# A change to a kernel

A Trainium2 kernel in Tile for eight cores. Each change is traced through the code before it is run; then its result is given, and at the end why.

## The inputs

From the reference program:

~~~python
kernel_name = 'mk_adaln_d1_jaxref_r4_0c9ad8'
~~~

The reference program's inputs, by name, type and shape, before any split over the cores:

~~~text
L0_attn_X_embed: bfloat16 [2, 4096, 256]
L0_attn_Wq: bfloat16 [256, 256]
L0_attn_bq: bfloat16 [256]
L0_attn_Wk: bfloat16 [256, 256]
L0_attn_bk: bfloat16 [256]
L0_attn_Wv: bfloat16 [256, 256]
L0_attn_bv: bfloat16 [256]
L0_attn_Wo: bfloat16 [256, 256]
L0_attn_bo: bfloat16 [256]
L0_ffn_Wg: bfloat16 [256, 8]
L0_ffn_bg: bfloat16 [8]
L0_ffn_W1: bfloat16 [8, 256, 512]
L0_ffn_b1: bfloat16 [8, 512]
L0_ffn_W2: bfloat16 [8, 512, 256]
L0_ffn_b2: bfloat16 [8, 256]
L0_ffn_gamma: bfloat16 [256]
L0_ffn_beta: bfloat16 [256]
L0_c: bfloat16 [2, 256]
L0_wmod: bfloat16 [256, 1536]
~~~

## The kernel

This version passes the check below.

~~~python
import math
import concourse.bass as bass
import concourse.tile as tile
from concourse import mybir
from concourse.masks import make_identity
F32 = mybir.dt.float32
BF16 = mybir.dt.bfloat16
I16 = mybir.dt.int16
ALU = mybir.AluOpType
ACTF = mybir.ActivationFunctionType
AX = mybir.AxisListType
PSUM = bass.MemoryType.PSUM
P = 128
D = 256
NB = 4
BT = 256
NG = 16
NE = 8
FF = 512
SLOTS_PER_BLOCK, SIDE = 76, 44
SCALE = 1.0 / 256.0
SHIFT = 40.0
LOG2E = 1.4426950408889634
QMUL = SCALE * 128.0 * LOG2E
ESC = math.log(2.0) / 128.0
SLOTS = (3, 2)
EXP_A = 0.33188182
EXP_B = 0.66855135 / 0.33188182
YBIAS = 128.0 * (127.0 + math.log2(EXP_A))
LN_EPS = 1e-5
Z_LEAST, Z_MOST = 1e-25, 1e30
ORDERED = {mybir.EngineType.PE, mybir.EngineType.DVE, mybir.EngineType.Activation, mybir.EngineType.Pool}
GROUPS = [list(range(8))]
def input_shard_spec():
    return {
        "L0_attn_X_embed": ("core_a", ("core_b", "hbm"), None),
        "L0_c": ("core_a", None),
    }
def kernel(tc: tile.TileContext, ins: dict, outs: list) -> None:
    nc = tc.nc
    with (
        tc.tile_pool(name="const", bufs=1) as cp,
        tc.tile_pool(name="blk", bufs=2) as bp,
        tc.tile_pool(name="ework", bufs=4) as ep,
        tc.tile_pool(name="work", bufs=1) as wp,
        tc.tile_pool(name="small", bufs=4) as sp,
        tc.tile_pool(name="dram", bufs=2, space=bass.MemoryType.DRAM) as dp,
        tc.tile_pool(name="psS", bufs=1, space=PSUM) as psS,
        tc.tile_pool(name="psR", bufs=1, space=PSUM) as psR,
        tc.tile_pool(name="psM", bufs=2, space=PSUM) as psM,
        nc.allow_low_precision("bf16 operands"),
        nc.allow_non_contiguous_dma("small parameter loads"),
    ):
        _body(tc, nc, ins, outs, cp, bp, ep, wp, sp, dp, psS, psR, psM)
def _body(tc, nc, ins, outs, cp, bp, ep, wp, sp, dp, psS, psR, psM):
    X = ins["L0_attn_X_embed"]
    state = {"alone": True, "n": 0}
    def view(t, shape):
        v = t[0 : shape[0], 0 : math.prod(shape[1:])]
        return v if len(shape) == 2 else v.rearrange("p (a b) -> p a b", a=shape[1])
    def score_tile():
        n = SLOTS[state["n"] % 2]
        state["n"] += 1
        return psS.tile([P, n * 512], F32, name=f"sc{n}", tag=f"sc{n}"), n
    def unit():
        return psM.tile([P, 512], F32, name="unit", tag="unit")
    def mps(shape, dt=F32):
        t = unit()[:]
        return view(t if dt == F32 else t.bitcast(dt), shape)
    x_sb = cp.tile([P, 8, D], BF16, name="x_sb")
    xv = X.rearrange("a (t p) d -> p (a t) d", p=P)
    c_col = cp.tile([P, 2], BF16, name="c_col")
    nc.scalar.dma_start(out=c_col[:], in_=ins["L0_c"].rearrange("o (k p) -> p (o k)", p=P))
    nc.sync.dma_start(out=x_sb[:, 0:2], in_=xv[:, 0:2])
    wmod = cp.tile([P, 2, 6 * D], BF16, name="wmod")
    wmv = ins["L0_wmod"].rearrange("(k p) m -> p k m", p=P)
    nc.scalar.dma_start(out=wmod[:, :, 0 : 2 * D], in_=wmv[:, :, 0 : 2 * D])
    def load_w(name, m, eng):
        t = cp.tile([P, 2, m], BF16, name=name)
        eng.dma_start(out=t[:], in_=ins[name].rearrange("(k p) m -> p k m", p=P))
        return t
    def load_col(name, eng):
        t = cp.tile([P, 2], BF16, name=name + "_col")
        eng.dma_start(out=t[:], in_=ins[name].rearrange("(k p) -> p k", p=P))
        f = cp.tile([P, 2], F32, name=name + "_f")
        nc.scalar.copy(f[:], t[:])
        return f
    wk = load_w("L0_attn_Wk", D, nc.sync)
    wq = load_w("L0_attn_Wq", D, nc.sync)
    bk_f = load_col("L0_attn_bk", nc.sync)
    bq_f = load_col("L0_attn_bq", nc.scalar)
    bv_f = load_col("L0_attn_bv", nc.sync)
    wv = load_w("L0_attn_Wv", D, nc.scalar)
    nc.scalar.dma_start(out=wmod[:, :, 2 * D :], in_=wmv[:, :, 2 * D :])
    mhalf = cp.tile([P, 2], F32, name="mhalf")
    nc.gpsimd.memset(mhalf[:], -0.5)
    ident = cp.tile([P, P], BF16, name="ident")
    make_identity(nc, ident[:])
    ones_rf = cp.tile([1, P], F32, name="ones_rf")
    nc.vector.memset(ones_rf[:], 1.0)
    ones_cf = cp.tile([P, 1], F32, name="ones_cf")
    nc.vector.memset(ones_cf[:], 1.0)
    qTs = [cp.tile([P, 8, BT], BF16, name=f"qT{i}") for i in range(2)]
    kTs = [cp.tile([P, NG, BT], BF16, name=f"kT{i}") for i in range(2)]
    nc.vector.memset(kTs[0][:], 0.0)
    nc.vector.memset(qTs[0][:], 0.0)
    wz = [cp.tile([P, 48], BF16, name=f"wz{i}") for i in range(6)]
    identf = cp.tile([P, P], F32, name="identf")
    gsum = cp.tile([P, 8], BF16, name="gsum")
    def more_constants():
        nc.gpsimd.tensor_copy(identf[:], ident[:])
        nc.vector.tensor_reduce(gsum[:], ident[:].rearrange("p (g x) -> p g x", x=16), AX.X, ALU.add)
        for t in wz:
            nc.gpsimd.memset(t[:], 0.0)
    s_col = cp.tile([P, 2], BF16, name="s_col")
    th = sp.tile([P, 2], F32, name="th")
    nc.scalar.activation(th[:], c_col[:], ACTF.Tanh, scale=0.5)
    nc.vector.tensor_scalar(th[:], th[:], 1.0, 0.5, ALU.add, ALU.mult)
    nc.vector.tensor_tensor(s_col[:], th[:], c_col[:], ALU.mult)
    def mod_cols(p0, name):
        t = cp.tile([P, 2, 2], F32, name=name)
        mp = mps([P, 2, 2])
        for n in range(2):
            for m in range(2):
                for k in range(2):
                    o = (p0 + n) * D + m * P
                    nc.tensor.matmul(
                        mp[:, n, m : m + 1], lhsT=wmod[:, k, o : o + P], rhs=s_col[:, k : k + 1],
                        start=k == 0, stop=k == 1,
                    )
        nc.vector.tensor_copy(t[:, 0], mp[:, 0])
        nc.vector.tensor_scalar(t[:, 1], mp[:, 1], 1.0, None, ALU.add)
        return t[:, 0], t[:, 1]
    sa, ca = mod_cols(0, "mod_a")
    late = {}
    def prep():
        kT0 = kTs[0]
        w1 = cp.tile([P, NE, 2, FF], BF16, name="w1")
        w2 = cp.tile([P, NE, 4, D], BF16, name="w2")
        w1v = ins["L0_ffn_W1"].rearrange("e (k p) f -> p e k f", p=P)
        w2v = ins["L0_ffn_W2"].rearrange("e (k p) d -> p e k d", p=P)
        wo = load_w("L0_attn_Wo", D, nc.sync)
        def bcast_row(name, n):
            t = cp.tile([P, n], BF16, name=name + "_bc")
            nc.gpsimd.dma_start(out=t[:], in_=ins[name][:].partition_broadcast(P))
            return t
        bo_bc = bcast_row("L0_attn_bo", D)
        bg_bc = bcast_row("L0_ffn_bg", NE)
        gam_bc = bcast_row("L0_ffn_gamma", D)
        bet_bc = bcast_row("L0_ffn_beta", D)
        yield 0
        late["wg"] = load_w("L0_ffn_Wg", NE, nc.sync)
        b2 = cp.tile([NE, D], BF16, name="b2")
        nc.sync.dma_start(out=b2[:], in_=ins["L0_ffn_b2"][:])
        b1_ld = cp.tile([NE, FF], BF16, name="b1_ld")
        nc.sync.dma_start(out=b1_ld[:], in_=ins["L0_ffn_b1"][:])
        nc.sync.dma_start(out=x_sb[:, 2:8], in_=xv[:, 2:8])
        for e in range(0, NE, 2):
            nc.gpsimd.tensor_copy(w1[:, e, 0, 0:1], kT0[:, NG - 1, 0:1])
            nc.gpsimd.tensor_copy(w2[:, e, 0, 0:1], kT0[:, NG - 1, 0:1])
            nc.sync.dma_start(out=w1[:, e : e + 2], in_=w1v[:, e : e + 2])
            nc.sync.dma_start(out=w2[:, e : e + 2], in_=w2v[:, e : e + 2])
        nc.gpsimd.memset(kTs[1][:], 0.0)
        nc.gpsimd.memset(qTs[1][:], 0.0)
        yield 0
        late["sb"], late["cb"] = mod_cols(3, "mod_b")
        yield 0
        gab = cp.tile([P, 2, D], F32, name="gab")
        gp = mps([P, 2, D])
        for n, part in enumerate((2, 5)):
            for k in range(2):
                nc.tensor.matmul(
                    gp[:, n], lhsT=s_col[:, k : k + 1].to_broadcast([P, P]),
                    rhs=wmod[:, k, part * D : (part + 1) * D], start=k == 0, stop=k == 1,
                )
        nc.vector.tensor_copy(gab[:], gp)
        yield 0
        gmag = wp.tile([P, 2, D], F32, name="gmag", bufs=1)
        gsgn = wp.tile([P, 2, D], F32, name="gsgn", bufs=1)
        nc.vector.tensor_scalar(gsgn[:], gab[:], 0.0, 2.0, ALU.is_ge, ALU.mult)
        nc.vector.tensor_scalar(gsgn[:], gsgn[:], -1.0, None, ALU.add)
        nc.vector.scalar_tensor_tensor(gmag[:], gab[:], -1.0, gab[:], ALU.mult, ALU.max)
        nc.vector.scalar_tensor_tensor(gab[:], gmag[:], 0.25, gsgn[:], ALU.max, ALU.mult)
        wo_g = cp.tile([P, 2, D], BF16, name="wo_g")
        for k in range(2):
            nc.gpsimd.tensor_tensor(wo_g[:, k], wo[:, k], gab[:, 0], ALU.mult)
        gbo = cp.tile([P, D], F32, name="gbo")
        nc.gpsimd.tensor_tensor(gbo[:], bo_bc[:], gab[:, 0], ALU.mult)
        ggam = cp.tile([P, D], F32, name="ggam")
        nc.gpsimd.tensor_tensor(ggam[:], gam_bc[:], gab[:, 1], ALU.mult)
        gbet = cp.tile([P, D], F32, name="gbet")
        nc.gpsimd.tensor_tensor(gbet[:], bet_bc[:], gab[:, 1], ALU.mult)
        bg_f = cp.tile([P, NE], F32, name="bg_f")
        nc.gpsimd.tensor_copy(bg_f[:], bg_bc[:])
        b1c = cp.tile([P, 4, NE], F32, name="b1c")
        late.update(w1=w1, w2=w2, b2=b2, wo_g=wo_g, gbo=gbo, ggam=ggam, gbet=gbet, bg_f=bg_f, b1c=b1c)
        yield 0
        tp = mps([P, 4, NE], BF16)
        for ft in range(4):
            nc.tensor.transpose(tp[:, ft], b1_ld[:, ft * P : (ft + 1) * P], ident[0:NE, 0:NE])
        nc.vector.tensor_copy(b1c[:], tp)
        yield 0
    def ln_stats(srcs, n2):
        mv = sp.tile([P, 2, 2], F32, name="mv" + n2)
        for t in range(2):
            st = sp.tile([P, 6], F32, name="st" + n2)
            nc.vector.bn_stats(st[:], srcs[t])
            nc.vector.bn_aggr(mv[:, t], st[:])
        rs = sp.tile([P, 2], F32, name="rs" + n2)
        ve = sp.tile([P, 2], F32, name="ve" + n2)
        nc.vector.tensor_scalar(ve[:], mv[:, :, 1], LN_EPS, None, ALU.add)
        nc.gpsimd.tensor_tensor(rs[:], ve[:], mhalf[:], ALU.pow)
        return mv, rs
    def to_feature_major(dst, src, sc, sh):
        tp = mps([P, 4, P], BF16)
        for k in range(2):
            for t in range(2):
                nc.tensor.transpose(tp[:, 2 * k + t], src[:, t, k * P : (k + 1) * P], ident[:])
        yield 1
        for k in range(2):
            src_k = tp[:, 2 * k : 2 * k + 2].rearrange("p a b -> p (a b)")
            if state["alone"] and k:
                nc.scalar.activation(dst[:, k], src_k, ACTF.Identity, bias=sh[:, k : k + 1], scale=sc[:, k : k + 1])
            else:
                nc.vector.tensor_scalar(dst[:, k], src_k, sc[:, k : k + 1], sh[:, k : k + 1], ALU.mult, ALU.add)
        yield 2
    blocks = [dict() for _ in range(NB)]
    def proj(j):
        b = blocks[j]
        xs = [x_sb[:, 2 * j + t] for t in range(2)]
        mv, rs = ln_stats(xs, "1")
        if j == 0:
            more_constants()
        yield 2
        yield 2
        xh = wp.tile([P, 2, D], BF16, name="xh")
        for t in range(2):
            nc.vector.tensor_scalar(xh[:, t], xs[t], mv[:, t, 0:1], rs[:, t : t + 1], ALU.subtract, ALU.mult)
        yield 2
        hT = bp.tile([P, 2, BT], BF16, name="hT")
        yield from to_feature_major(hT, xh, ca, sa)
        def project(wt, evac):
            pp = mps([P, 2, BT])
            for m in range(2):
                for k in range(2):
                    nc.tensor.matmul(pp[:, m], lhsT=wt[:, k, m * P : (m + 1) * P], rhs=hT[:, k], start=k == 0, stop=k == 1)
            yield 1
            for m in range(2):
                evac(m, pp[:, m])
            yield 0
        kT, qT = kTs[j % 2], qTs[j % 2]
        kd = dp.tile([P, 2, BT], BF16, name="kd")
        qd = dp.tile([P, 2, BT], BF16, name="qd")
        kn = wp.tile([P, 2, BT], BF16, name="kn", bufs=1)
        qn = wp.tile([P, 2, BT], BF16, name="qn", bufs=1)
        ksq = wp.tile([P, 2, BT], BF16, name="ksq", bufs=1)
        qsq = wp.tile([P, 2, BT], BF16, name="qsq", bufs=1)
        def evac_k(m, ps):
            if state["alone"] and m:
                nc.scalar.activation(kn[:, m], ps, ACTF.Identity, bias=bk_f[:, m : m + 1], scale=1.0)
            else:
                nc.vector.tensor_scalar(kn[:, m], ps, bk_f[:, m : m + 1], None, ALU.add)
            nc.sync.dma_start(out=kd[:, m], in_=kn[:, m])
        def evac_q(m, ps):
            nc.vector.tensor_scalar(qn[:, m], ps, bq_f[:, m : m + 1], QMUL, ALU.add, ALU.mult)
            (nc.scalar if state["alone"] else nc.sync).dma_start(out=qd[:, m], in_=qn[:, m])
        yield from project(wk, evac_k)
        yield from project(wq, evac_q)
        kdv = kd[:].rearrange("(g x) m l -> x m g l", x=16)
        qdv = qd[:].rearrange("(g x) m l -> x m g l", x=16)
        for i in range(2):
            for m in range(2):
                nc.sync.dma_start(out=kT[64 * i : 64 * i + 16, m * 8 : m * 8 + 8], in_=kdv[:, m])
            (nc.scalar if state["alone"] else nc.sync).dma_start(out=qT[64 * i : 64 * i + 16], in_=qdv[:, i])
        def norms():
            nc.vector.tensor_tensor(qsq[:], qn[:], qn[:], ALU.mult)
            nc.vector.tensor_tensor(ksq[:], kn[:], kn[:], ALU.mult)
            yield 2
            npm = mps([P, 64])
            for w, sq in enumerate((qsq, ksq)):
                for t in range(2):
                    for m in range(2):
                        o = w * 32 + t * 16 + m * 8
                        nc.tensor.matmul(npm[:, o : o + 8], lhsT=sq[:, m, t * P : (t + 1) * P], rhs=gsum[:], start=True, stop=True)
            yield 1
            qmx = sp.tile([P, 1], F32, name="qmx")
            nc.vector.tensor_reduce(qmx[:], npm[:, 0:32], AX.X, ALU.max)
            nb = bp.tile([P, 2 * NG], F32, name="nb")
            nc.vector.tensor_scalar(nb[:], npm[:, 32:64], -0.5 * ESC * QMUL, SHIFT, ALU.mult, ALU.add)
            yield 2
            qt = mps([1, P])
            nc.tensor.transpose(qt, qmx[:], identf[:])
            yield 1
            q1 = sp.tile([1, 1], F32, name="q1")
            nc.vector.tensor_reduce(q1[:], qt, AX.X, ALU.max)
            yield 2
            qb = mps([P, 1])
            nc.tensor.matmul(qb, lhsT=ones_rf[:], rhs=q1[:], start=True, stop=True)
            yield 1
            qbs = sp.tile([P, 1], F32, name="qbs")
            nc.vector.tensor_scalar(qbs[:], qb, -0.5 * ESC / QMUL, None, ALU.mult)
            nc.vector.tensor_scalar(nb[:], nb[:], qbs[:], None, ALU.add)
            nbd = bp.tile([P, 2 * NG], F32, name="nbd")
            nc.vector.tensor_scalar(nbd[:], nb[:], 1.0 / ESC, YBIAS, ALU.mult, ALU.add)
            b["nb"], b["nbd"], b["kT"], b["qT"] = nb, nbd, kT, qT
            yield 0
        def evac_v(m, ps):
            nc.vector.tensor_scalar(vT[:, m], ps, bv_f[:, m : m + 1], None, ALU.add)
        vT = bp.tile([P, 2, BT], BF16, name="vT")
        b["vT"] = vT
        if state["alone"]:
            yield from norms()
            yield from project(wv, evac_v)
        else:
            yield from project(wv, evac_v)
            yield from norms()
    def rsum(R, w, E, n, first, last):
        par, cbk = divmod(n, 2)
        for q in range(4):
            g = cbk * 8 + q * 2 + par
            i, s, o = g // 8, (g % 8) // 2, g % 2
            col = (s * 2 + i) * 512 + o * 256
            lo = 16 - 16 * par
            nc.tensor.matmul(
                R[32 * q : 32 * q + 32, cbk], lhsT=w[:, lo : lo + 32], rhs=E[:, col : col + 256],
                start=first and par == 0, stop=last and par == 1,
                tile_position=(0, 32 * q), skip_group_check=True,
            )
    def score(b, dst, bt, p):
        kT, qT = b["kT"], b["qT"]
        half, g = divmod(bt, NG)
        s, i = divmod(p, 2)
        nc.tensor.matmul(
            dst, lhsT=kT[64 * i : 64 * i + 64, g, half * P : (half + 1) * P],
            rhs=qT[64 * i : 64 * i + 64, 2 * s : 2 * s + 2].rearrange("p a b -> p (a b)"),
            start=True, stop=True, tile_position=(64 * i, 0),
        )
    pend = []
    ready = []
    okall = cp.tile([P, NB], F32, name="okall")
    def check_z(j, zall):
        ok = sp.tile([P, 32], F32, name="ok")
        nc.vector.tensor_scalar(ok[:], zall[:], Z_LEAST, None, ALU.is_ge)
        nc.vector.scalar_tensor_tensor(ok[:], zall[:], Z_MOST, ok[:], ALU.is_le, ALU.mult)
        nc.vector.tensor_reduce(okall[:, j : j + 1], ok[:], AX.X, ALU.min)
    def share_ok():
        okm = cp.tile([P, 8], F32, name="okm")
        oke = cp.tile([P, 8, 8], F32, name="oke")
        nc.vector.tensor_reduce(okm[:, 0:1], okall[:], AX.X, ALU.min)
        nc.vector.tensor_copy(okm[:, 1:8], okm[:, 0:1].to_broadcast([P, 7]))
        with tc.collective(replica_groups=GROUPS, shared_outs=[oke[:]], sems=1) as cc:
            (recv,) = cc.sems
            inc = cc.remote_dma_broadcast_einops(oke[:], okm[:], remote_sem=recv, repeat="R p f -> S p R f")
            cc.wait_inc(recv, inc, acquire=[oke[:]])
        return oke
    def count_ok(oke):
        okp = sp.tile([P, 1], F32, name="okp")
        nc.vector.tensor_reduce(okp[:], oke[:].rearrange("p a b -> p (a b)"), AX.X, ALU.min)
        cps = mps([1, 1])
        nc.tensor.matmul(cps, lhsT=okp[:], rhs=ones_cf[:], start=True, stop=True)
        cnt = cp.tile([1, 1], mybir.dt.int32, name="cnt")
        nc.vector.tensor_copy(cnt[:], cps)
        return cnt
    def attn_true_max(j):
        b = blocks[j]
        R = psR.tile([P, 2, BT], F32, name="R")
        b["R"] = R
        for bt in range(32):
            E = ep.tile([P, 4096], BF16, name="E", bufs=7)
            zp = sp.tile([P, 8], F32, name="zp", bufs=10)
            mx = sp.tile([P, 4], F32, name="mx")
            z1 = sp.tile([P, 1], F32, name="z1")
            for again in range(2):
                for c in range(8):
                    du = unit()
                    score(b, du[:], bt, c)
                    if not again:
                        if c == 0:
                            nc.vector.tensor_reduce(z1[:], du[:], AX.X, ALU.max)
                        else:
                            nc.vector.tensor_reduce(mx[:, 0:1], du[:], AX.X, ALU.max)
                            nc.vector.tensor_tensor(z1[:], z1[:], mx[:, 0:1], ALU.max)
                    else:
                        nc.scalar.activation(
                            E[:, c * 512 : (c + 1) * 512], du[:], ACTF.Exp, bias=mx[:, 1:2], scale=ESC,
                            accum_out=zp[:, 0:1] if c == 0 else zp[:, 1:2],
                        )
                        if c:
                            nc.vector.tensor_tensor(zp[:, 0:1], zp[:, 0:1], zp[:, 1:2], ALU.add)
                if not again:
                    nc.vector.tensor_scalar(mx[:, 1:2], z1[:], -ESC, None, ALU.mult)
            nc.vector.reciprocal(wz[bt % 4][:, 16:32], zp[:, 0:1].to_broadcast([P, 16]))
            for n in range(4):
                rsum(R, wz[bt % 4], E, n, bt == 0, bt == 31)
    def attn(j, side):
        b = blocks[j]
        nb = b["nb"]
        R = psR.tile([P, 2, BT], F32, name="R")
        b["R"] = R
        zall = bp.tile([P, 32], F32, name="zall")
        b["zall"] = zall
        nbd = b["nbd"]
        st = {"live": [iter(g) for g in side], "held": None}
        def advance(g):
            r = next(g, None)
            if r is None:
                st["live"].remove(g)
            st["held"] = g if r == 1 else None
            return r
        def step():
            late_one = None
            if st["held"] is not None:
                g = st["held"]
                if advance(g) == 2:
                    late_one = g
            for g in st["live"]:
                if g is not late_one:
                    if advance(g) is not None:
                        return
        def flush():
            if st["held"] is not None:
                advance(st["held"])
        now = [0]
        powers = []
        squares = []
        zsums, zrecs = [], []
        due, nr, nw = [], [0], [0]
        steps = [0]
        def piece():
            rec, p = powers.pop(0)
            bt = rec["bt"]
            du = unit()
            score(b, du[:], bt, p)
            quarters(2)
            yi = ep.tile([P, 512], I16, name="yi", bufs=2)
            um = ep.tile([P, 512], I16, name="um", bufs=3)
            pw = ep.tile([P, 512], I16, name="pw", bufs=4)
            w2 = ep.tile([P, 512], F32, name="w2", bufs=4)
            nc.vector.tensor_scalar(yi[:], du[:], nbd[:, bt : bt + 1], 0.0, ALU.add, ALU.max)
            square()
            nc.vector.tensor_scalar(um[:], yi[:], 127, 0x3F80, ALU.bitwise_and, ALU.bitwise_or)
            uf = um[:].bitcast(BF16)
            nc.gpsimd.tensor_tensor(w2[:], uf, uf, ALU.mult)
            nc.vector.tensor_scalar(pw[:], yi[:], 0x7F80, None, ALU.bitwise_and)
            squares.append((now[0] + 2, rec, p, pw, w2))
        def square():
            if squares and squares[0][0] <= now[0]:
                _, rec, p, pw, w2 = squares.pop(0)
                nc.vector.scalar_tensor_tensor(
                    rec["E"][:, p * 512 : (p + 1) * 512], w2[:], EXP_B, pw[:].bitcast(BF16), ALU.add, ALU.mult,
                    accum_out=rec["zp"][:, p : p + 1],
                )
                if p == 7:
                    zsums.append((now[0] + 1, rec))
        def quarters(n):
            for _ in range(n):
                if not due or due[0][0] > now[0]:
                    return
                k = nr[0]
                rsum(R, *due[0][1:], k % 4, k < 4, k >= 124)
                nr[0] += 1
                if k % 4 == 3:
                    due.pop(0)
        def slot():
            now[0] += 1
            t = now[0]
            if zrecs and zrecs[0][0] <= t:
                _, rec = zrecs.pop(0)
                w = wz[nw[0] % 6]
                nw[0] += 1
                nc.vector.reciprocal(w[:, 16:32], zall[:, rec["bt"] : rec["bt"] + 1].to_broadcast([P, 16]))
                due.append((t + 2, w, rec["E"]))
            owed = steps[0] * SLOTS_PER_BLOCK < t * SIDE and st["live"]
            done = False
            if powers and (not owed or len(powers) > 3):
                flush()
                piece()
                done = True
            if owed or not done and st["live"]:
                steps[0] += 1
                step()
            quarters(2)
            square()
            if zsums and zsums[0][0] <= t:
                _, rec = zsums.pop(0)
                nc.vector.tensor_reduce(zall[:, rec["bt"] : rec["bt"] + 1], rec["zp"][:, rec["z"]], AX.X, ALU.add)
                zrecs.append((t + 1, rec))
        bal = [0.0, 0.0]
        for bt in range(32):
            E = ep.tile([P, 4096], BF16, name="E", bufs=7)
            zp = sp.tile([P, 8], F32, name="zp", bufs=10)
            nz = 2 if bal[1] <= bal[0] else 3
            total = sum(SLOTS[(state["n"] + c) % 2] for c in range(nz))
            rec = dict(bt=bt, E=E, zp=zp, z=slice(8 - (8 - total) - nz, 8))
            p0 = 0
            for c in range(nz):
                sc, n = score_tile()
                for u in range(n):
                    score(b, sc[:, u * 512 : (u + 1) * 512], bt, p0 + u)
                k = total - nz + c
                nc.scalar.activation(
                    E[:, p0 * 512 : (p0 + n) * 512], sc[:], ACTF.Exp,
                    bias=nb[:, bt : bt + 1], scale=ESC, accum_out=zp[:, k : k + 1],
                )
                p0 += n
                bal[0] += 427 * n + 236
                slot()
            powers += [(rec, p) for p in range(total, 8)]
            if total == 8:
                zsums.append((now[0] + 2, rec))
            bal[1] += 240 + 1720 * (8 - total) + 850 * SIDE / 32
        while powers or squares or zsums or zrecs:
            slot()
        now[0] += 9
        quarters(999)
        check_z(j, zall)
        print("left", j, now, steps, bal, len(st["live"]))
        while st["live"]:
            step()
    def post(j, alone):
        b = blocks[j]
        w1, w2, b1c = late["w1"], late["w2"], late["b1c"]
        oT = wp.tile([P, 2, BT], BF16, name="oT")
        nc.vector.tensor_tensor(oT[:], b["R"][:], b["vT"][:], ALU.mult)
        xb = wp.tile([P, 2, D], F32, name="xb", bufs=1)
        for t in range(2):
            nc.gpsimd.tensor_tensor(xb[:, t], x_sb[:, 2 * j + t], late["gbo"][:], ALU.add)
        yield 2
        x1 = wp.tile([P, 2, D], F32, name="x1", bufs=1)
        ap = mps([P, 2, D])
        for t in range(2):
            for k in range(2):
                nc.tensor.matmul(ap[:, t], lhsT=oT[:, k, t * P : (t + 1) * P], rhs=late["wo_g"][:, k], start=k == 0, stop=k == 1)
        yield 1
        nc.vector.tensor_tensor(x1[:], ap, xb[:], ALU.add)
        yield 0
        mv, rs = ln_stats([x1[:, 0], x1[:, 1]], "2")
        yield 2
        yield 2
        xh = wp.tile([P, 2, D], BF16, name="xh2")
        for t in range(2):
            nc.vector.tensor_scalar(xh[:, t], x1[:, t], mv[:, t, 0:1], rs[:, t : t + 1], ALU.subtract, ALU.mult)
        yield 2
        h2 = wp.tile([P, 2, BT], BF16, name="h2")
        yield from to_feature_major(h2, xh, late["cb"], late["sb"])
        xg = wp.tile([P, 2, D], F32, name="xg", bufs=1)
        for t in range(2):
            nc.gpsimd.tensor_tensor(xg[:, t], x1[:, t], late["gbet"][:], ALU.add)
        yield 0
        gates = wp.tile([P, 2, NE], F32, name="gates")
        gatb = wp.tile([P, 2, NE], BF16, name="gatb")
        lp = mps([P, 2, NE])
        for t in range(2):
            for k in range(2):
                nc.tensor.matmul(lp[:, t], lhsT=h2[:, k, t * P : (t + 1) * P], rhs=late["wg"][:, k], start=k == 0, stop=k == 1)
        yield 1
        lg = sp.tile([P, 2, NE], F32, name="lg")
        nc.vector.tensor_tensor(lg[:], lp, late["bg_f"][:].rearrange("p (a e) -> p a e", a=1).to_broadcast([P, 2, NE]), ALU.add)
        m8 = sp.tile([P, 2, 8], F32, name="m8")
        lm = sp.tile([P, 2, NE + 1], F32, name="lm")
        for t in range(2):
            nc.vector.max(m8[:, t], lg[:, t])
        for t in range(2):
            nc.vector.tensor_scalar(lm[:, t, 0:NE], lg[:, t], m8[:, t, 0:1], None, ALU.subtract)
        nc.vector.tensor_tensor(lm[:, :, NE], m8[:, :, 1], m8[:, :, 0], ALU.subtract)
        nc.vector.memset(m8[:, :, 2:8], 3e38)
        yield 2
        ex = sp.tile([P, 2, NE + 1], F32, name="ex")
        nc.scalar.activation(ex[:], lm[:], ACTF.Exp)
        rep = sp.tile([P, 2, NE], F32, name="rep")
        for t in range(2):
            nc.vector.match_replace(rep[:, t], m8[:, t], lg[:, t], 3e38)
        nc.vector.tensor_tensor(rep[:], rep[:], lg[:], ALU.not_equal)
        yield 2
        rd = sp.tile([P, 2], F32, name="rd")
        nc.vector.tensor_scalar(rd[:], ex[:, :, NE], 1.0, None, ALU.add)
        nc.vector.reciprocal(rd[:], rd[:])
        for t in range(2):
            nc.vector.scalar_tensor_tensor(gates[:, t], ex[:, t, 0:NE], rd[:, t : t + 1], rep[:, t], ALU.mult, ALU.mult)
        nc.vector.tensor_copy(gatb[:], gates[:])
        yield 2
        y = wp.tile([P, 2, D], F32, name="y", bufs=1)
        def y_start():
            gT = wp.tile([NE, 2, P], BF16, name="gT")
            tp = mps([NE, 2, P], BF16)
            for t in range(2):
                nc.tensor.transpose(tp[:, t], gatb[:, t], ident[:])
            yield 1
            nc.vector.tensor_copy(gT[:], tp)
            yield 2
            yp = mps([P, 2, D])
            for t in range(2):
                nc.tensor.matmul(yp[:, t], lhsT=gT[:, t], rhs=late["b2"][:], start=True, stop=False, skip_group_check=True)
                for k in range(2):
                    nc.tensor.matmul(
                        yp[:, t, k * P : (k + 1) * P], lhsT=h2[:, k, t * P : (t + 1) * P], rhs=ident[:],
                        start=False, stop=True, skip_group_check=True,
                    )
            yield 1
            nc.vector.tensor_copy(y[:], yp)
            yield 0
        if not alone:
            yield from y_start()
        def up(h1, hp, e, f0):
            for a in range(2):
                for k in range(2):
                    o = (f0 + a) * P
                    nc.tensor.matmul(hp[:, a], lhsT=w1[:, e, k, o : o + P], rhs=h2[:, k], start=k == 0, stop=k == 1)
            yield 1
            for a in range(2):
                ft = f0 + a
                if alone and a:
                    nc.scalar.activation(h1[:, ft], hp[:, a], ACTF.Relu, bias=b1c[:, ft, e : e + 1], scale=1.0)
                else:
                    nc.vector.tensor_scalar(h1[:, ft], hp[:, a], b1c[:, ft, e : e + 1], 0.0, ALU.add, ALU.max)
        def down(yp, h1, e):
            for t in range(2):
                for ft in range(4):
                    nc.tensor.matmul(yp[:, t], lhsT=h1[:, ft, t * P : (t + 1) * P], rhs=w2[:, e, ft], start=ft == 0, stop=ft == 3)
            yield 1
            for t in range(2):
                nc.vector.scalar_tensor_tensor(y[:, t], yp[:, t], gates[:, t, e : e + 1], y[:, t], ALU.mult, ALU.add)
        def part(sc, n):
            return sc[:, n * 512 : (n + 1) * 512].rearrange("p (a b) -> p a b", a=2)
        pend = None
        for e in range(NE):
            h1 = wp.tile([P, 4, BT], BF16, name="h1", bufs=3)
            if alone:
                sc, _ = score_tile()
                for n in range(2):
                    yield from up(h1, part(sc, n), e, 2 * n)
                if e == 0:
                    yield from y_start()
                if pend is not None:
                    yield from down(*pend)
                pend = (unit()[:].rearrange("p (a b) -> p a b", a=2), h1, e)
            else:
                for n in range(2):
                    yield from up(h1, mps([P, 2, BT]), e, 2 * n)
                    yield 0
                if pend is not None:
                    yield from down(mps([P, 2, D]), *pend)
                    yield 0
                pend = (h1, e)
        if alone:
            yield from down(*pend)
        else:
            yield from down(mps([P, 2, D]), *pend)
            yield 0
        mv, rs = ln_stats([y[:, 0], y[:, 1]], "3")
        yield 2
        yield 2
        o = wp.tile([P, 2, D], BF16, name="o")
        for t in range(2):
            nc.vector.tensor_scalar(y[:, t], y[:, t], mv[:, t, 0:1], rs[:, t : t + 1], ALU.subtract, ALU.mult)
            e = nc.vector if alone else nc.gpsimd
            e.tensor_tensor(y[:, t], y[:, t], late["ggam"][:], ALU.mult)
            e.tensor_tensor(o[:, t], y[:, t], xg[:, t], ALU.add)
        yield 0
        every = bp.tile([P, 8, 2 * D], BF16, name="every", bufs=1)
        with tc.collective(replica_groups=GROUPS, shared_outs=[every[:]], sems=1) as cc:
            (recv,) = cc.sems
            inc = cc.remote_dma_broadcast_einops(
                every[:], o[:].rearrange("p t d -> p (t d)"), remote_sem=recv, repeat="R p f -> S p R f"
            )
            cc.wait_inc(recv, inc, acquire=[every[:]])
        out = outs[0].rearrange("n l d -> (n l) d").rearrange("(r j t p) d -> j p r t d", r=8, j=NB, t=2)
        for t in range(2):
            nc.sync.dma_start(out=out[j][:, :, t], in_=every[:].rearrange("p r (t d) -> p r t d", t=2)[:, :, t])
        yield 0
    def chain(*gens):
        for g in gens:
            yield from g
    for _ in proj(0):
        pass
    state["alone"] = False
    for j in range(NB):
        gens = [proj(j + 1)] if j + 1 < NB else []
        if j == 0:
            gens = [chain(prep(), *gens)]
        else:
            gens.append(post(j - 1, False))
        with tc.manual_schedule(engines=ORDERED):
            attn(j, gens)
    state["alone"] = True
    oke = share_ok()
    for _ in post(NB - 1, True):
        pass
    count = nc.values_load(count_ok(oke)[0:1, 0:1], min_val=0, max_val=P)
    with tc.If(count < P):
        for j in range(NB):
            for _ in proj(j):
                pass
            attn_true_max(j)
            for _ in post(j, True):
                pass
~~~

## The check

Each version is built for the chip and then run in the instruction-level simulator with its race detector on. The run must end, and the outputs must be finite and agree with the reference within bounds. A version can fail by a data race, a semaphore race, a deadlock, NaN or inf, wrong values, a read of memory that it has not written, or a refusal by the build. The simulator fills memory that was never written with NaN and refuses most reads of bytes that still belong to an earlier tile. Tile gives a tile its slot at its first write; tiles of one tag take their slots in the order in which the code first writes them, while other ready work may be reordered; a deadlock over slots is found when the kernel is built. The race detector takes semaphore waits and drains, with what follows from them, as order. Queue order serves between TensorE's matmuls and transposes, except in the row-tile case below; on another engine it does not order a compute instruction's write after an earlier compute instruction's read, whatever the distance. It also counts as data races, when nothing orders them, two engines on one PSUM bank and 32-partition quadrant, reads included; two matmuls from different row tiles of one tiling mode into one bank and quadrant; and two Pool instructions in which different Q7 cores both read or both write the same 16 partitions, the cores being counted from each operand's start partition. A wait on an engine's compute instruction covers its earlier compute instructions. Most reads of SBUF or PSUM bytes last written under another tensor's name are refused, padding included.

## Change 1, to the kernel above

~~~diff
--- before.py
+++ after.py
@@ -306,7 +306,7 @@
             yield 0
         def evac_v(m, ps):
             nc.vector.tensor_scalar(vT[:, m], ps, bv_f[:, m : m + 1], None, ALU.add)
-        vT = bp.tile([P, 2, BT], BF16, name="vT")
+        vT = bp.tile([P, 2, BT], BF16, name="vT", bufs=3)
         b["vT"] = vT
         if state["alone"]:
             yield from norms()
@@ -392,43 +392,46 @@
             nc.vector.reciprocal(wz[bt % 4][:, 16:32], zp[:, 0:1].to_broadcast([P, 16]))
             for n in range(4):
                 rsum(R, wz[bt % 4], E, n, bt == 0, bt == 31)
-    def attn(j, side):
-        b = blocks[j]
-        nb = b["nb"]
-        R = psR.tile([P, 2, BT], F32, name="R")
-        b["R"] = R
-        zall = bp.tile([P, 32], F32, name="zall")
-        b["zall"] = zall
-        nbd = b["nbd"]
-        st = {"live": [iter(g) for g in side], "held": None}
+    def attention():
+        live = []
+        held = [None]
+        now = [0]
+        powers = []
+        squares = []
+        zsums, zrecs = [], []
+        due = []
+        cur = []
+        nr, nw = [0], [0]
+        nz_of = [0] * NB
+        base = [0, 0, 0]
+        posts = []
+        steps = [0]
+        bal = [0.0, 0.0]
         def advance(g):
             r = next(g, None)
             if r is None:
-                st["live"].remove(g)
-            st["held"] = g if r == 1 else None
+                live.remove(g)
+            if r == 1:
+                held[0] = g
+            elif held[0] is g:
+                held[0] = None
             return r
         def step():
             late_one = None
-            if st["held"] is not None:
-                g = st["held"]
+            if held[0] is not None:
+                g = held[0]
                 if advance(g) == 2:
                     late_one = g
-            for g in st["live"]:
+            for g in list(live):
                 if g is not late_one:
                     if advance(g) is not None:
                         return
         def flush():
-            if st["held"] is not None:
-                advance(st["held"])
-        now = [0]
-        powers = []
-        squares = []
-        zsums, zrecs = [], []
-        due, nr, nw = [], [0], [0]
-        steps = [0]
+            if held[0] is not None:
+                advance(held[0])
         def piece():
             rec, p = powers.pop(0)
-            bt = rec["bt"]
+            bt, b = rec["bt"], rec["b"]
             du = unit()
             score(b, du[:], bt, p)
             quarters(2)
@@ -436,7 +439,7 @@
             um = ep.tile([P, 512], I16, name="um", bufs=3)
             pw = ep.tile([P, 512], I16, name="pw", bufs=4)
             w2 = ep.tile([P, 512], F32, name="w2", bufs=4)
-            nc.vector.tensor_scalar(yi[:], du[:], nbd[:, bt : bt + 1], 0.0, ALU.add, ALU.max)
+            nc.vector.tensor_scalar(yi[:], du[:], b["nbd"][:, bt : bt + 1], 0.0, ALU.add, ALU.max)
             square()
             nc.vector.tensor_scalar(um[:], yi[:], 127, 0x3F80, ALU.bitwise_and, ALU.bitwise_or)
             uf = um[:].bitcast(BF16)
@@ -454,69 +457,89 @@
                     zsums.append((now[0] + 1, rec))
         def quarters(n):
             for _ in range(n):
-                if not due or due[0][0] > now[0]:
+                if posts:
                     return
-                k = nr[0]
-                rsum(R, *due[0][1:], k % 4, k < 4, k >= 124)
+                j, k = divmod(nr[0], 128)
+                if k % 4 == 0:
+                    cur[:] = [d for d in due if d[0] <= now[0] and d[2]["j"] == j][:1]
+                    if not cur:
+                        return
+                    due.remove(cur[0])
+                _, w, rec = cur[0]
+                if k == 0:
+                    rec["b"]["R"] = psR.tile([P, 2, BT], F32, name="R")
+                rsum(rec["b"]["R"], w, rec["E"], k % 4, k < 4, k >= 124)
                 nr[0] += 1
-                if k % 4 == 3:
-                    due.pop(0)
+                if k == 127:
+                    posts.append((now[0] + 2, rec["j"]))
         def slot():
             now[0] += 1
             t = now[0]
+            if posts and posts[0][0] <= t:
+                j = posts.pop(0)[1]
+                if j + 1 < NB:
+                    live.insert(0, post(j, False))
+                    advance(live[0])
             if zrecs and zrecs[0][0] <= t:
                 _, rec = zrecs.pop(0)
                 w = wz[nw[0] % 6]
                 nw[0] += 1
+                zall = rec["b"]["zall"]
                 nc.vector.reciprocal(w[:, 16:32], zall[:, rec["bt"] : rec["bt"] + 1].to_broadcast([P, 16]))
-                due.append((t + 2, w, rec["E"]))
-            owed = steps[0] * SLOTS_PER_BLOCK < t * SIDE and st["live"]
+                due.append((t + 2, w, rec))
+                nz_of[rec["j"]] += 1
+                if nz_of[rec["j"]] == 32:
+                    check_z(rec["j"], zall)
+            owed = (steps[0] - base[0]) * SLOTS_PER_BLOCK < (t - base[1]) * SIDE and live
             done = False
-            if powers and (not owed or len(powers) > 3):
+            if powers and (not owed or len(powers) > 2 or powers[0][0]["j"] < base[2]):
                 flush()
                 piece()
                 done = True
-            if owed or not done and st["live"]:
+            if owed or not done and live:
                 steps[0] += 1
                 step()
             quarters(2)
             square()
             if zsums and zsums[0][0] <= t:
                 _, rec = zsums.pop(0)
-                nc.vector.tensor_reduce(zall[:, rec["bt"] : rec["bt"] + 1], rec["zp"][:, rec["z"]], AX.X, ALU.add)
+                nc.vector.tensor_reduce(rec["b"]["zall"][:, rec["bt"] : rec["bt"] + 1], rec["zp"][:, rec["z"]], AX.X, ALU.add)
                 zrecs.append((t + 1, rec))
-        bal = [0.0, 0.0]
-        for bt in range(32):
-            E = ep.tile([P, 4096], BF16, name="E", bufs=7)
-            zp = sp.tile([P, 8], F32, name="zp", bufs=10)
-            nz = 2 if bal[1] <= bal[0] else 3
-            total = sum(SLOTS[(state["n"] + c) % 2] for c in range(nz))
-            rec = dict(bt=bt, E=E, zp=zp, z=slice(8 - (8 - total) - nz, 8))
-            p0 = 0
-            for c in range(nz):
-                sc, n = score_tile()
-                for u in range(n):
-                    score(b, sc[:, u * 512 : (u + 1) * 512], bt, p0 + u)
-                k = total - nz + c
-                nc.scalar.activation(
-                    E[:, p0 * 512 : (p0 + n) * 512], sc[:], ACTF.Exp,
-                    bias=nb[:, bt : bt + 1], scale=ESC, accum_out=zp[:, k : k + 1],
-                )
-                p0 += n
-                bal[0] += 427 * n + 236
+        for j in range(NB):
+            b = blocks[j]
+            if j + 1 < NB:
+                live.append(chain(prep(), proj(1)) if j == 0 else proj(j + 1))
+            b["zall"] = bp.tile([P, 32], F32, name="zall")
+            base[:] = steps[0], now[0], j
+            for bt in range(32):
+                E = ep.tile([P, 4096], BF16, name="E", bufs=7)
+                zp = sp.tile([P, 8], F32, name="zp", bufs=10)
+                nz = 2 if bal[1] <= bal[0] and len(powers) < 3 and (j + 1 < NB or bt < 29) else 3
+                total = sum(SLOTS[(state["n"] + c) % 2] for c in range(nz))
+                rec = dict(j=j, b=b, bt=bt, E=E, zp=zp, z=slice(total - nz, 8))
+                p0 = 0
+                for c in range(nz):
+                    sc, n = score_tile()
+                    for u in range(n):
+                        score(b, sc[:, u * 512 : (u + 1) * 512], bt, p0 + u)
+                    k = total - nz + c
+                    nc.scalar.activation(
+                        E[:, p0 * 512 : (p0 + n) * 512], sc[:], ACTF.Exp,
+                        bias=b["nb"][:, bt : bt + 1], scale=ESC, accum_out=zp[:, k : k + 1],
+                    )
+                    p0 += n
+                    bal[0] += 427 * n + 236
+                    slot()
+                powers += [(rec, p) for p in range(total, 8)]
+                if total == 8:
+                    zsums.append((now[0] + 2, rec))
+                bal[1] += 240 + 1720 * (8 - total) + 850 * SIDE / 32
+            print("block", j, now, steps, bal, len(live), len(powers))
+            while j + 1 < NB and "nb" not in blocks[j + 1]:
                 slot()
-            powers += [(rec, p) for p in range(total, 8)]
-            if total == 8:
-                zsums.append((now[0] + 2, rec))
-            bal[1] += 240 + 1720 * (8 - total) + 850 * SIDE / 32
-        while powers or squares or zsums or zrecs:
+        while powers or squares or zsums or zrecs or due or live or nr[0] < NB * 128:
             slot()
-        now[0] += 9
-        quarters(999)
-        check_z(j, zall)
-        print("left", j, now, steps, bal, len(st["live"]))
-        while st["live"]:
-            step()
+        print("end", now)
     def post(j, alone):
         b = blocks[j]
         w1, w2, b1c = late["w1"], late["w2"], late["b1c"]
@@ -674,14 +697,8 @@
     for _ in proj(0):
         pass
     state["alone"] = False
-    for j in range(NB):
-        gens = [proj(j + 1)] if j + 1 < NB else []
-        if j == 0:
-            gens = [chain(prep(), *gens)]
-        else:
-            gens.append(post(j - 1, False))
-        with tc.manual_schedule(engines=ORDERED):
-            attn(j, gens)
+    with tc.manual_schedule(engines=ORDERED):
+        attention()
     state["alone"] = True
     oke = share_ok()
     for _ in post(NB - 1, True):
~~~

### Trace

1. Hunks in order.
- `vT` in pool `bp` gets `bufs=3`.
- `attn(j, side)` becomes one `attention()`; `live`, `held`, `powers`, `squares`, `zsums`, `zrecs`, `due`, `nr`, `nw`, `steps` and `bal` now span four blocks.
- `advance` clears `held` only for its own generator; `step` iterates a copy.
- `piece` takes `b` from the record: `kT`, `qT`, `nbd` by block.
- `quarters` picks records by block, allocates `R` (psR, one buffer) at k == 0 and fills `posts` at k == 127.
- `slot` starts `post(j, False)` from `posts`, runs `check_z` after 32 reciprocals, measures `owed` from `base`, and forces pieces of an older block.
- The main loop appends `proj(j + 1)`, waits for `"nb"`, then drains.
- One `tc.manual_schedule` covers everything.

2. `vT` space: one tile is 2*256*2 = 1024 B per partition. Large items: E 7*8192 = 57344, w1 and w2 32768, kT and qT 24576, `every` 8192, other const about 25 KiB, other ework 17 KiB, wp about 27 KiB. The sum is near 189 KiB, and with the rest of `blk` and the `small` pool near 201 KiB, against about 208 KiB usable, as the Trainium skill's SBUF page gives it. More than 5 KiB remains. Three buffers are useful: vT(j+2) may be written before `post(j)` reads vT(j), and its slot is that of vT(j-1), read a block earlier.

3. Does a leftover piece of block j read `kT` after `proj(j + 2)` overwrote it? Both use `kTs[j % 2]`, and a score written later in the code would get new keys. At the end of a block `powers` holds at most 5 (`nz` is 2 only with `len(powers) < 3`, adding 3). The clause `powers[0][0]["j"] < base[2]` forces one piece per slot, so the last is issued by slot 5 of block j+1. Owed steps fall at t = 1, 2 and 4 (0 < 44, 76 < 88, 152 < 176), then t = 6. The new projection yields 2, 2, 2, then transposes, then two projections before the DMA into `kT`. It is far from that at slot 5, so the forcing clause settles it. `nbd` and `nb` (two buffers) are rewritten later still, in `norms`.

4. R, one PSUM bank. At nr = 127, `posts.append((now[0] + 2, rec["j"]))`; every further `quarters` returns at `if posts:`. The slot that pops it calls `advance(live[0])`, which issues `oT = R * vT` before `yield 2`. Only then can nr = 128 give j = 1, k = 0 and a new R. The new tile's first write therefore follows the old one's last read in code order, and TensorE's wait is on an earlier VectorE instruction. For j = 3 no post starts, R stays, and `post(NB - 1, True)` reads it. Start flags: k < 4 covers n = 0..3 of the first record and k >= 124 those of the last, as before.

5. Selection: `cur` is refilled only when k % 4 == 0, with a record of the same j, so four calls share one w and E. `due.remove` compares tuples; each slot adds at most one entry, so the first members differ and no tile comparison is reached. Entries of j+1 ahead of entries of j are skipped by `d[2]["j"] == j`.

6. Can the delay at a boundary exhaust E (7) or `wz` (6)? Worst case: 5 powers left. Pieces run in slots 1 to 5. The last square is at slot 7, `zsums` is due at 8, the reciprocal runs at 9, and `due` is ready at 11. The last quarters come at 11 or 12, and `posts` pops at about 14. Meanwhile bt0 uses slots 1-3 (5 powers force nz = 3), bt1 at least 4-5, then three powers force nz = 3 again: 6-8, 9-10 at best, 11-13. About five new E tiles exist before quarters resume. The tile seven back from bt5 is bt30 of the old block, already consumed; bt6 needs bt31, consumed by slot 12; bt7 needs bt0, consumed soon after slot 14 at up to 4 quarters per slot. Thus no activation waits on a later rsum. For `wz`, reciprocals ahead of slot 14 are the last of block j and two or three of j+1, fewer than six, so no pending weight is overwritten.

7. Could `post(j)` start while `post(j - 1)` lives, with x1 or y in one buffer? That would put a slot's release behind its waiter on VectorE. `post` sits at the front of `live`, costing about 39 steps; proj costs about 12. A block has about 85 slots, hence at least 49 owed steps plus slots without a piece. `while j + 1 < NB and "nb" not in blocks[j + 1]: slot()` holds the next block until proj is through norms. The next post comes about 12 slots later still. The overlap does not arise.

8. psM, two buffers: each `yield 1` leaves one unit unread. `slot` calls `flush()` before `piece()`, and so before its `unit()`. `step` advances the held generator first, and its continuation yields 0 or 2, never a second unread unit. With post inserted while proj is held, the immediate `advance(live[0])` takes no unit and returns 2; the `elif held[0] is g` form keeps proj held. No unit is lost, so at most two are open.

9. `zall`: its slot comes at the first reduce. `check_z(j)` fires at `nz_of == 32`, after all 32 columns were reduced, early in block j+1; zall(j+2) comes a block later. All `okall` columns are written before `share_ok`: the drain loop runs until nr reaches 512, and nr = 512 implies 128 reciprocals. `z=slice(total - nz, 8)` equals the old expression: total 8, nz 3 gives 5:8; total 7 gives 4:8; total 5, nz 2 gives 3:8.

10. Termination and names: with no pieces, `owed or not done and live` steps every slot, so `live` empties. `post` and `chain` are defined before `attention()` is called. `late` is filled because `prep` precedes `proj(1)` in the chain. PSUM stays 5 + 1 + 2 = 8 banks. New operands keep their old engines and start partitions. How the scheduler treats one long manual block is not printed.

11. Weighing: no fault was found. The riskiest new access is a leftover piece reading block j's `kT` in block j+1, closed by `powers[0][0]["j"] < base[2]`; next is the reuse of R, closed by `if posts: return`. The remaining doubt is a slot deadlock around E or the posts from step counts estimated by hand. The forecast is that the version will pass.

Verdict before the run: it passes the check (chance of passing: 80 in 100).

### Result

The version passed the check.

## Why change 1 passed

A near version deadlocked:

~~~text
concourse.bass_interp.DeadlockException: Deadlock detected!
Tile nbd_2062 (needed by I-2063, InstTensorScalarPtr from kernel.py::304) is waiting for a slot of tag 'nbd' (without tag= or offset=, a tile's tag is its name) of pool 'blk' (bufs=2); all of that tag's slots are held by nbd_273, nbd_875.
Tile unit_2101 (needed by I-2102, InstMatmult from kernel.py::333) is waiting for a slot of tag 'unit' (without tag= or offset=, a tile's tag is its name) of pool 'psM' (bufs=2); all of that tag's slots are held by unit_2069, unit_2086.
If the tiles on a line above must be live at the same time, raise bufs= for their tag or give some of them another tag.
[cut]
~~~

From that version to this one:

~~~diff
--- before.py
+++ after.py
@@ -404,4 +404,5 @@
         nr, nw = [0], [0]
         nz_of = [0] * NB
+        base = [0, 0, 0]
         posts = []
         steps = [0]
@@ -490,7 +491,7 @@
                 if nz_of[rec["j"]] == 32:
                     check_z(rec["j"], zall)
-            owed = steps[0] * SLOTS_PER_BLOCK < t * SIDE and live
+            owed = (steps[0] - base[0]) * SLOTS_PER_BLOCK < (t - base[1]) * SIDE and live
             done = False
-            if powers and (not owed or len(powers) > 3):
+            if powers and (not owed or len(powers) > 2 or powers[0][0]["j"] < base[2]):
                 flush()
                 piece()
@@ -510,4 +511,5 @@
                 live.append(chain(prep(), proj(1)) if j == 0 else proj(j + 1))
             b["zall"] = bp.tile([P, 32], F32, name="zall")
+            base[:] = steps[0], now[0], j
             for bt in range(32):
                 E = ep.tile([P, 4096], BF16, name="E", bufs=7)
~~~

The easiest place to break is a leftover piece of block j issued in block j+1. It reads `b["nbd"]`, and `nbd` in pool `blk` has two buffers. `proj(j + 2)`, running in that block, writes the third, which needs block j's slot. The deciding rule is in the text of the check, and the message shows the wait: a tile takes its slot at first write, so that write waits for the last reader of block j's tile. If that reader comes later in code on the same engine, the order that `tc.manual_schedule` fixes closes a cycle.

`powers[0][0]["j"] < base[2]` issues one old piece per slot, and at most five are left, so they end by slot 5. `base` restarts the step count, so only the steps of slots 1, 2 and 4 are owed by then, far from `norms`.

The near version had neither. Steps not taken while `live` was empty in block 0 stayed owed, so `owed` stayed true and up to three old pieces could wait. Its message shows `nbd_2062` waiting on `nbd_273` and `nbd_875`, likely blocks 2, 0 and 1. `unit_2101`, needed at line 333 by the matmul in `score`, is a piece's score tile, with both `unit` slots likely held behind the blocked instruction. The build found this, so no program existed. Those lines would also have let `proj(2)` overwrite `kTs[0]` before the old piece's score: likely wrong values, not run.

On a chip. No chip run of this version is shown, and a pass in the simulator leaves that open.

The trace in hindsight. The result refutes no step. Step 3 decided it: it asked about leftover pieces, found at most 5 of them, placed owed steps at t = 1, 2, 4 and 6, and closed on the forcing clause; these recount. It led with `kT` and named `nbd` second, while the near version's message names `nbd`. The result settles the doubt of step 11 about a slot deadlock around E or the posts, and that of step 10 about one long manual block. Steps 6 and 7 rest on estimated slot and step counts; the pass agrees with them.

To carry over. When work queued for one block may be issued during the next, count how late the last old item is issued, and compare it with the first write that reuses a buffer the item reads; check also that a pacing counter kept across blocks cannot carry debt that starves the old items.
